# A change to a kernel

A Trainium2 kernel in Tile for eight cores. Each change is traced through the code before it is run; then its result is given, and at the end why.

## The inputs

From the reference program:

~~~python
kernel_name = 'mk_macaron_d2_jaxref_r8_5182d2'
~~~

The reference program's inputs, by name, type and shape, before any split over the cores:

~~~text
L0_attn_hidden_states: bfloat16 [2, 1024, 256]
L0_attn_Wq: bfloat16 [256, 256]
L0_attn_Wk: bfloat16 [256, 256]
L0_attn_Wv: bfloat16 [256, 256]
L0_attn_Wo: bfloat16 [256, 256]
L0_ffn_proj1: bfloat16 [1024, 256]
L0_ffn_proj1_bias: bfloat16 [1024]
L0_ffn_proj2: bfloat16 [256, 1024]
L0_ffn_proj2_bias: bfloat16 [256]
L0_ffn_gate_w: bfloat16 [256, 8]
L1_attn_Wq: bfloat16 [2048, 256]
L1_attn_Wk: bfloat16 [512, 256]
L1_attn_Wv: bfloat16 [512, 256]
L1_attn_Wo: bfloat16 [256, 2048]
L1_attn_bo: bfloat16 [256]
L1_ffn_W1: bfloat16 [6, 1024, 256]
L1_ffn_B1: bfloat16 [6, 1024]
L1_ffn_W2: bfloat16 [6, 256, 1024]
L1_ffn_B2: bfloat16 [6, 256]
L1_ffn_LN_G: bfloat16 [5, 256]
L1_ffn_LN_B: bfloat16 [5, 256]
~~~

## The kernel

This version passes the check below.

~~~python
import numpy as np
import ml_dtypes
from contextlib import ExitStack
from concourse import mybir, bass
from concourse.masks import make_identity
dt = mybir.dt
AF = mybir.ActivationFunctionType
ALU = mybir.AluOpType
AX = mybir.AxisListType
BF = dt.bfloat16
F32 = dt.float32
EPS = 1e-5
BETA = 0.5
LO, HI = 1e-20, 1e20
def input_shard_spec():
    return {}
def _tables():
    t = np.arange(8)[:, None] + 8 * np.arange(128)[None, :]
    p = np.arange(128)
    inv = 1.0 / (10000.0 ** (np.arange(0, 16, 2, dtype=np.float64) / 16.0))
    ang = t[:, None, :] * inv[p % 8][None, :, None]
    sgn = np.where(p % 16 < 8, -1.0, 1.0)[None, :, None]
    cs = np.concatenate([np.cos(ang), np.sin(ang) * sgn], axis=2).astype(np.float32)
    R, r = p // 16, p % 16
    q = np.arange(16)
    c = np.arange(8)
    m = (8 * r + R)[None, :, None] <= (8 * q[None, None, :] + c[:, None, None])
    neg = np.zeros((8, 128, 128), np.float32)
    for g in range(4):
        neg[:, 32 * g:32 * g + 16, :] = np.where(m, 0.0, -1e30).transpose(0, 2, 1)
    eye = np.tile((p[:, None] % 32 == q[None, :]).astype(np.float32), (8, 1, 4))
    hm = np.concatenate([p[:, None] // 16 == c[None, :], (p[:, None] // 16) % 2 == np.arange(2)[None, :]],
                        axis=1).astype(np.float32)
    key = (128 * np.arange(8)[:, None, None] + 8 * np.arange(16)[None, None, :]
           + np.arange(8)[None, :, None]).reshape(-1)
    full = (key[None, None, :] <= t[:, :, None]).astype(ml_dtypes.bfloat16)
    f32 = np.concatenate([cs, np.tile(hm, (8, 1, 1))], axis=2)
    keep = np.repeat(m.astype(np.float32), 4, axis=2)
    b16 = np.concatenate([neg, eye, keep], axis=2).astype(ml_dtypes.bfloat16)
    tab = np.concatenate([f32, np.ascontiguousarray(b16).view(np.float32)], axis=2)
    return np.ascontiguousarray(tab), full
def kernel(tc, ins, outs):
    nc = tc.nc
    out = outs[0]
    V, S, G, T = nc.vector, nc.scalar, nc.gpsimd, nc.tensor
    tab_np, full_np = _tables()
    tab_d = nc.inline_tensor(tab_np, name="tables")
    full_d = nc.inline_tensor(full_np, name="full_mask")
    GRP = [list(range(8))]
    with tc.sbuf_pool(name="const", bufs=1) as cp, \
            tc.sbuf_pool(name="work", bufs=2) as wp, \
            tc.psum_pool(name="psum", bufs=1) as pp, \
            tc.manual_schedule(engines={mybir.EngineType.Pool, mybir.EngineType.PE, mybir.EngineType.SP,
                                        mybir.EngineType.Activation, mybir.EngineType.DVE}):
        ab = {"es": ExitStack()}
        def banks(nm):
            ab["es"].close()
            ab["es"] = ExitStack()
            ab["pool"] = ab["es"].enter_context(tc.psum_pool(name=nm, bufs=1))
        def A(shape):
            return ab["pool"].tile(shape, F32, name="A", tag="A", bufs=4)
        def A2():
            return ab["pool"].tile([128, 2, 512], F32, name="AA", tag="AA", bufs=2)
        banks("psA0")
        def Y(shape, dtype=F32):
            if "spare" in ab:
                return A(shape)
            return pp.tile(shape, dtype, name="Y", tag="Y", bufs=2)
        def TP(shape, dtype=BF):
            return pp.tile(shape, dtype, name="T", tag="T", bufs=2)
        def W(shape, dtype, tag, bufs=2):
            return wp.tile(shape, dtype, name=tag, tag=tag, bufs=bufs)
        es0 = ExitStack()
        ap0 = es0.enter_context(tc.sbuf_pool(name="a0", bufs=1))
        pida = nc.scalar.partition_id()
        def wT(src, kt, cols, nm, pool=cp, eng=None):
            t_ = pool.tile([128, kt, cols], BF, name=nm)
            (eng or nc.sync).dma_start_transpose(out=t_[:], in_=src[:, :])
            return t_
        vecg = ap0.tile([20, 128], BF, name="vecg")
        nc.sync.dma_start(out=vecg[0:10], in_=ins["L1_ffn_LN_G"].rearrange("n (a p) -> (n a) p", p=128))
        nc.sync.dma_start(out=vecg[10:20], in_=ins["L1_ffn_LN_B"].rearrange("n (a p) -> (n a) p", p=128))
        b2p = cp.tile([128, 256], BF, name="b2p")
        nc.sync.dma_start(out=b2p[:], in_=ins["L0_ffn_proj2_bias"][:].partition_broadcast(128))
        xb = ap0.tile([128, 2, 256], BF, name="xb")
        Xv = ins["L0_attn_hidden_states"].rearrange("b (p j) d -> j p b d", j=8)
        nc.scalar.dma_start(out=xb[:], in_=Xv[bass.ds(pida, 1)].rearrange("j p b d -> (j p) b d"))
        wz = ap0.tile([128, 512], BF, name="wz")
        V.memset(wz[:], 0.0)
        p1r = cp.tile([128, 1024], BF, name="p1r")
        V.memset(p1r[:], 0.0)
        nc.scalar.dma_start(out=p1r[0:1, :], in_=ins["L0_ffn_proj1_bias"].rearrange("(a p) -> a p", a=1))
        tab = cp.tile([128, 394], F32, name="tab")
        nc.scalar.dma_start(out=tab[:], in_=tab_d[bass.ds(pida, 1)].rearrange("j p f -> (j p) f"))
        cs = tab[:, 0:256].rearrange("p (a f) -> p a f", a=2)
        hm = tab[:, 256:266]
        mneg = tab[:, 266:330].bitcast(BF)
        eye = tab[:, 330:362].bitcast(BF).rearrange("p (h q) -> p h q", q=16)
        keep = tab[:, 362:394].bitcast(BF)
        def table(func):
            S.preload_act_table(func)
        table(AF.Gelu)
        p1T = wT(ins["L0_ffn_proj1"], 2, 1024, "p1T")
        p2T = wT(ins["L0_ffn_proj2"], 8, 256, "p2T")
        b1r = ap0.tile([128, 1024], BF, name="b1r")
        V.memset(b1r[:], 0.0)
        nc.sync.dma_start(out=b1r[0:6, :], in_=ins["L1_ffn_B1"][:, :])
        wkT = wT(ins["L0_attn_Wk"], 2, 256, "wkT", ap0)
        wvT = wT(ins["L0_attn_Wv"], 2, 256, "wvT", ap0)
        wqT = wT(ins["L0_attn_Wq"], 2, 256, "wqT", ap0)
        W1T = [wT(ins["L1_ffn_W1"][i], 2, 1024, f"W1T{i}") for i in range(2)]
        idn = cp.tile([128, 128], BF, name="idn")
        make_identity(nc, idn[:])
        nhalf = cp.tile([128, 1], F32, name="nhalf")
        G.memset(nhalf[:], -0.5)
        ones = cp.tile([128, 1], F32, name="ones")
        G.memset(ones[:], 1.0)
        stl = [cp.tile([128, 9], F32, name=f"st{k}") for k in range(4)]
        for k in range(4):
            V.memset(stl[k][:, 6:8], 0.0)
            V.memset(stl[k][:, 8:9], 256.0 * EPS)
        def warm(n, lhsT=None):
            for _ in range(n):
                T.matmul(out=A([128, 512])[:], lhsT=wz[:, 0:128] if lhsT is None else lhsT, rhs=wz[:],
                         start=True, stop=True)
        warm(13)
        onr = cp.tile([128, 128], BF, name="onr")
        V.memset(onr[:], 1.0)
        cnt = [0]
        x0 = [xb[:, 0, :], xb[:, 1, :]]
        xt = [[cp.tile([128, 256], F32, name=f"x{k}_{b}")[:] for b in range(2)] for k in range(3)]
        nh1 = [cp.tile([128, 256], BF, name=f"nh1_{b}") for b in range(2)]
        nb1 = [cp.tile([128, 256], BF, name=f"nb1_{b}") for b in range(2)]
        nbs = cp.tile([128, 256], BF, name="nbs")
        h1t = cp.tile([128, 8, 128], BF, name="h1t")
        def ln_stat(src, to=None):
            st = stl[cnt[0] % 4]
            cnt[0] += 1
            mv, rs = to or (W([128, 2], F32, "mv", 4), W([128, 1], F32, "rs", 4))
            V.bn_stats(out=st[:, 0:6], in_=src)
            V.bn_aggr(out=mv[:], in_=st[:])
            G.tensor_tensor(out=rs[:], in0=mv[:, 1:2], in1=nhalf[:], op=ALU.pow)
            return mv, rs
        def ln_norm(src, mv, rs, nh=None):
            if nh is None:
                nh = W([128, 256], BF, "nh", 4)
            V.tensor_scalar(out=nh[:], in0=src, scalar1=mv[:, 0:1], scalar2=rs[:],
                            op0=ALU.subtract, op1=ALU.mult)
            return nh
        def ln_hat(src, nh=None):
            return ln_norm(src, *ln_stat(src), nh)
        def to_T(nh, dst):
            evac(trans(nh), dst, None)
        def evac(tp, dst=None, off=BETA):
            if dst is None:
                dst = W([128, 2, 128], BF, "nT")[:]
            if off is None:
                V.tensor_copy(out=dst, in_=tp[:])
            else:
                V.tensor_scalar(out=dst, in0=tp[:], scalar1=off, scalar2=None, op0=ALU.add)
            return dst
        def trans(nh):
            tp = TP([128, 2, 128])
            for k in range(2):
                T.transpose(out=tp[:, k, :], in_=nh[:, k * 128:(k + 1) * 128], identity=idn[:])
            return tp
        def mm1(nT, w1, brow=None, hT=None, hook=None):
            if hT is None:
                hT = W([128, 8, 128], BF, "hT", 3)
            for half in range(2):
                ps = A([128, 4, 128])
                for j in range(4):
                    hc = half * 4 + j
                    hs = slice(hc * 128, (hc + 1) * 128)
                    for k in range(2):
                        T.matmul(out=ps[:, j, :], lhsT=w1[:, k, hs], rhs=nT[:, k, :],
                                 start=k == 0, stop=k == 1 and brow is None)
                    if brow is not None:
                        T.matmul(out=ps[:, j, :], lhsT=brow[:, hs], rhs=onr[:], start=False, stop=True)
                if half == 0 and hook is not None:
                    hook()
                for j in range(0, 4, 2):
                    S.activation(out=hT[:, 4 * half + j:4 * half + j + 2, :], in_=ps[:, j:j + 2, :], func=AF.Gelu)
            return hT
        def mm2a(hT, w2, nb, y=None):
            y = Y([128, 256]) if y is None else y
            T.matmul(out=y[:], lhsT=idn[:], rhs=nb, start=True, stop=False)
            for hc in range(4):
                T.matmul(out=y[:], lhsT=hT[:, hc, :], rhs=w2[:, hc, :], start=False, stop=False)
            return y
        def mm2b(y, hT, w2):
            for hc in range(4, 8):
                T.matmul(out=y[:], lhsT=hT[:, hc, :], rhs=w2[:, hc, :], start=False, stop=hc == 7)
        st_ = [{}, {}]
        GAP = []
        def ready(t):
            d = st_[t]
            d["nT"] = evac(trans(d["nh"]), None, d["off"])
            if d.get("nbl") is not None:
                d.pop("nbl")()
        def half_step(t, w1, w2, post, other=None):
            d = st_[t]
            hT = mm1(d["nT"], w1, p1r if w1 is p1T else None)
            y = mm2a(hT, w2, d["nb"])
            if other is not None:
                other()
            mm2b(y, hT, w2)
            post(t, y)
        def post_mid(i, nh_out=None, nb_out=None):
            def f(t, y, st=None):
                d = st_[t]
                mv, rs = st or ln_stat(y[:])
                yc = W([128, 256], BF, "yc")
                V.tensor_scalar(out=yc[:], in0=y[:], scalar1=mv[:, 0:1], scalar2=None, op0=ALU.subtract)
                nh = W([128, 256], BF, "nh", 4) if nh_out is None else nh_out[t]
                V.tensor_scalar(out=nh[:], in0=yc[:], scalar1=rs[:], scalar2=None, op0=ALU.mult)
                nb = W([128, 256], BF, "nb", 4) if nb_out is None else nb_out[t]
                V.tensor_tensor(out=nb[:], in0=nh[:], in1=G_b[:, i, :], op=ALU.mult)
                if GAP:
                    GAP.pop(0)()
                d.update(nh=nh, nb=nb[:], off=BETA)
                add = lambda: G.tensor_tensor(out=nb[:], in0=nb[:], in1=LB1[:, i, :], op=ALU.add)
                if nb_out is None:
                    d["nbl"] = add
                else:
                    add()
            return f
        def start1(t, src, nh_out=None, nb_out=None, st=None):
            d = st_[t]
            nh = ln_norm(src, *(st or ln_stat(src)), nh_out)
            nb = W([128, 256], BF, "nb", 4) if nb_out is None else nb_out
            V.tensor_tensor(out=nb[:], in0=nh[:], in1=B2_0[:], op=ALU.add)
            d.update(nh=nh, nb=nb[:], off=BETA)
        def resid(dst, src):
            def f(t, y):
                V.scalar_tensor_tensor(out=dst[t], in0=y[:], scalar=0.5, in1=src[t], op0=ALU.mult, op1=ALU.add)
            return f
        def then(f, g):
            def h(t, y):
                f(t, y)
                g(t)
            return h
        def start0(t, src):
            d = st_[t]
            d.update(nh=ln_hat(src), nb=b2p[:], off=None)
        def flag_sum(sums, n):
            ok = W([128, n], F32, "ok", 1)
            V.tensor_scalar(out=ok[:], in0=sums, scalar1=LO, scalar2=None, op0=ALU.is_gt)
            V.scalar_tensor_tensor(out=ok[:], in0=sums, scalar=HI, in1=ok[:], op0=ALU.is_lt, op1=ALU.mult)
            okr = W([128, 1], F32, "okr", 1)
            V.tensor_reduce(out=okr[:], in_=ok[:], axis=AX.X, op=ALU.add)
            return okr
        def flag_reduce(okr):
            f = TP([1, 1], F32)
            T.matmul(out=f[:], lhsT=okr[:], rhs=ones[:], start=True, stop=True)
            fi = W([1, 1], dt.int32, "fi", 1)
            V.tensor_copy(out=fi[:], in_=f[:])
            return fi
        def load_flag(fi, n):
            _, (v,) = nc.values_load_multi_w_load_instructions(
                fi[:], min_val=0, max_val=n * 128, skip_runtime_bounds_check_because="a count of n*128 flags")
            return v
        def safe_head(fp, scale, nd):
            sm, p, pt, qf, kf, vf = (fp[k] for k in ("sm", "p", "pt", "qf", "kf", "vf"))
            for half in range(2):
                ps = A([128, 512])
                sl = slice(half * 512, half * 512 + 512)
                T.matmul(out=ps[:], lhsT=qf, rhs=kf[:, sl], start=True, stop=True)
                V.tensor_tensor(out=sm[:, sl], in0=ps[:], in1=m01[:, sl], op=ALU.mult)
            V.tensor_tensor(out=sm, in0=sm, in1=fp["mneg"], op=ALU.add)
            mx = W([128, 1], F32, "mx", 1)
            V.tensor_reduce(out=mx[:], in_=sm, axis=AX.X, op=ALU.max)
            V.tensor_scalar(out=sm, in0=sm, scalar1=mx[:], scalar2=None, op0=ALU.subtract)
            S.activation(out=p, in_=sm, func=AF.Exp, scale=scale)
            for half in range(2):
                tp = TP([128, 4, 128])
                for j in range(4):
                    T.transpose(out=tp[:, j, :], in_=p[:, (half * 4 + j) * 128:(half * 4 + j + 1) * 128],
                                identity=idn[:])
                V.tensor_copy(out=pt[:, half * 4:half * 4 + 4, :], in_=tp[:])
            c = Y([128, nd + 1])
            for kb in range(8):
                T.matmul(out=c[:], lhsT=pt[:, kb, :], rhs=vf[:, kb, :], start=kb == 0, stop=kb == 7)
            rc = W([128, 1], F32, "rcf", 1)
            V.reciprocal(out=rc[:], in_=c[:, nd:nd + 1])
            return c, rc
        def scratch(t0, t1, t2, t3, nd):
            fp = {"sm": t0.bitcast(F32), "kf": t1[:, 0:1024], "mneg": t1[:, 1024:2048],
                  "p": t2[:, 0:1024], "pt": t2[:, 1024:2048].rearrange("p (k f) -> p k f", f=128),
                  "qf": t3[:, 0:128], "cf": t3[:, 128:256],
                  "vf": t3[:, 256:256 + 8 * (nd + 1)].rearrange("p (k f) -> p k f", k=8)}
            V.tensor_scalar(out=fp["mneg"], in0=m01[:], scalar1=1.0, scalar2=3e38,
                            op0=ALU.subtract, op1=ALU.mult)
            return fp
        ap = ap0
        KG = ap.tile([128, 2, 8, 2, 128], BF, name="KG")
        VG = ap.tile([128, 2, 8, 272], BF, name="VG")
        P0 = [ap.tile([128, 16, 128], BF, name=f"P0_{k}") for k in range(8)]
        va = [ap.tile([128, 16, 17], BF, name=f"va{b}") for b in range(2)]
        kT = [ap.tile([128, 2, 128], BF, name=f"kT{b}") for b in range(2)]
        nTa = [ap.tile([128, 2, 128], BF, name=f"nTa{b}") for b in range(2)]
        qe = ap.tile([128, 2, 2, 2, 128], BF, name="qe")
        KB = ap.tile([128, 2, 2, 8, 8, 16], BF, name="KB")
        sums0 = ap.tile([128, 2, 16], F32, name="sums0")
        ctx0 = ap.tile([128, 2, 256], BF, name="ctx0")
        wkR = ap.tile([128, 2, 256], BF, name="wkR")
        wqR = ap.tile([128, 2, 256], BF, name="wqR")
        for b in range(2):
            G.memset(va[b][:, :, 16:17], 1.0)
        for kb in range(1, 6):
            G.memset(P0[kb][:, :, 0:16 * kb], 0.0)
        xa = xt[0]
        def rot(dst, src, f=G.tensor_copy):
            d4 = dst[:].rearrange("p k (h t e) -> p (k h) t e", t=2, e=8)
            s4 = src[:].rearrange("p k (h t e) -> p (k h) t e", t=2, e=8)
            for tw in range(2):
                f(out=d4[:, :, tw, :], in_=s4[:, :, 1 - tw, :])
        gT = cp.tile([128, 2, 6], F32, name="gT")
        lT = cp.tile([128, 2, 6], F32, name="lT")
        Lm = ap0.tile([128, 12, 128], BF, name="Lm")
        sel = ap0.tile([128, 6, 128], BF, name="sel")
        def prep_vec():
            gps = TP([128, 20])
            T.transpose(out=gps[:], in_=vecg[:], identity=idn[:20, :20])
            V.memset(gT[:, :, 0:1], 1.0)
            V.memset(lT[:, :, 0:1], -1.0 / 256.0)
            for k in range(2):
                V.tensor_copy(out=gT[:, k, 1:6], in_=gps[:, k:10:2])
                V.scalar_tensor_tensor(out=lT[:, k, 1:6], in0=gps[:, 10 + k:20:2], scalar=1.0 / BETA,
                                       in1=gT[:, k, 1:6], op0=ALU.mult, op1=ALU.subtract)
            V.tensor_scalar(out=lT[:, :, 1:6], in0=lT[:, :, 1:6], scalar1=1.0 / 256.0, scalar2=None, op0=ALU.mult)
        AS = [ap0.tile([128, 2, 512], BF, name=f"AS{i}") for i in range(2)]
        def prep_pe(i, half, alloc):
            sl = slice(half * 512, half * 512 + 512)
            aps = alloc()
            for k in range(2):
                T.matmul(out=aps[:], lhsT=Lm[:, 6 * k + i, :], rhs=W1T[i][:, k, sl], start=k == 0, stop=False)
                yield None
            T.matmul(out=aps[:], lhsT=sel[:, i, :], rhs=b1r[:, sl], start=False, stop=True)
            yield aps
        def prep_dv(i, half, src):
            sl = slice(half * 512, half * 512 + 512)
            for k in range(2):
                V.scalar_tensor_tensor(out=W1T[i][:, k, sl], in0=W1T[i][:, k, sl], scalar=gT[:, k, i:i + 1],
                                       in1=src, op0=ALU.mult, op1=ALU.add)
        def prep_act(i, half, dst):
            for aps in prep_pe(i, half, lambda: A([128, 512])):
                pass
            S.copy(out=dst, in_=aps[:])
        def prep_all():
            for i in range(2, 5):
                for half in range(2):
                    for aps in prep_pe(i, half, lambda: TP([128, 512], F32)):
                        if aps is not None:
                            prep_dv(i, half, aps[:])
                        yield
        PIECES = prep_all()
        def pieces(n):
            for _ in range(n):
                next(PIECES, None)
        cosb = cs[:, 0, :].unsqueeze(1).to_broadcast([128, 2, 128])
        sinb = cs[:, 1, :].unsqueeze(1).to_broadcast([128, 2, 128])
        def rope_mm(w, wr, nT, ps):
            for i, ww in enumerate((w, wr)):
                for d in range(2):
                    for k in range(2):
                        T.matmul(out=ps[:, i * 2 + d, :], lhsT=ww[:, k, d * 128:(d + 1) * 128],
                                 rhs=nT[:, k, :], start=k == 0, stop=k == 1)
        def rope_dve(ps, dst):
            rope_add(rope_mul(ps), dst)
        def rope_add(t, dst):
            V.tensor_tensor(out=dst, in0=t[0][:], in1=t[1][:], op=ALU.add)
        def rope_mul(ps):
            t1 = W([128, 2, 128], F32, "rt1")
            t2 = W([128, 2, 128], F32, "rt2")
            V.tensor_tensor(out=t1[:], in0=ps[:, 0:2, :], in1=cosb, op=ALU.mult)
            V.tensor_tensor(out=t2[:], in0=ps[:, 2:4, :], in1=sinb, op=ALU.mult)
            return t1, t2
        start0(0, x0[0])
        ready(0)
        warm(2)
        start0(1, x0[1])
        h0 = mm1(st_[0]["nT"], p1T, p1r)
        prep_vec()
        rot(wkR, wkT)
        y0 = mm2a(h0, p2T, b2p[:])
        ready(1)
        mm2b(y0, h0, p2T)
        resid(xa, x0)(0, y0)
        ln = ln_stat(xa[0])
        V.tensor_scalar(out=sel[:], in0=idn[:, 0:6].unsqueeze(2).to_broadcast([128, 6, 128]),
                        scalar1=1.0 / (256.0 * BETA), scalar2=None, op0=ALU.mult)
        st_[0].update(nh=ln_norm(xa[0], *ln))
        h1 = mm1(st_[1]["nT"], p1T, p1r)
        rot(wqR, wqT, S.copy)
        table(AF.Exp)
        to_T(st_[0]["nh"], nTa[0][:])
        V.tensor_copy(out=Lm[:], in_=lT[:].rearrange("p k n -> p (k n)").unsqueeze(2).to_broadcast([128, 12, 128]))
        y1 = mm2a(h1, p2T, b2p[:])
        mm2b(y1, h1, p2T)
        V.scalar_tensor_tensor(out=xa[1], in0=y1[:], scalar=0.5, in1=x0[1], op0=ALU.mult, op1=ALU.add)
        lnx = ln_stat(xa[1])
        with tc.collective(replica_groups=GRP, shared_outs=[KG[:], VG[:]], sems=4) as cc:
            incs = []
            def send0(b):
                incs.append(cc.remote_dma_broadcast_einops(
                    KG[:, b], kT[b][:], remote_sem=cc.sems[2 * b], repeat="R p b f -> S p R b f"))
                n = 0
                for a in range(8):
                    n += cc.remote_dma_broadcast_einops(
                        VG[:, b, a, :], va[b][16 * a:16 * a + 16].rearrange("p h e -> p (h e)"),
                        remote_sem=cc.sems[2 * b + 1], repeat="R r f -> S (R r) f")
                incs.append(n)
            def kv0(b):
                ps = A([128, 4, 128])
                rope_mm(wkT, wkR, nTa[b], ps)
                pv = A([128, 256])[:]
                for k in range(2):
                    T.matmul(out=pv, lhsT=nTa[b][:, k, :], rhs=wvT[:, k, :], start=k == 0, stop=k == 1)
                S.copy(out=va[b][:, :, 0:16], in_=pv.rearrange("p (h e) -> p h e", e=16))
                rope_dve(ps, kT[b][:])
            def q0m(b):
                ps = A([128, 4, 128])
                rope_mm(wqT, wqR, nTa[b], ps)
                return ps
            def q0v(b, t):
                q_ = W([128, 2, 128], BF, "q")
                rope_add(t, q_[:])
                for v_ in range(2):
                    V.tensor_scalar(out=qe[:, b, :, v_, :], in0=q_[:], scalar1=hm[:, 8 + v_:9 + v_], scalar2=None,
                                    op0=ALU.mult)
            kv0(0)
            send0(0)
            qp = q0m(0)
            prep_act(0, 0, AS[0][:, 0, :])
            to_T(ln_norm(xa[1], *lnx), nTa[1][:])
            q0v(0, rope_mul(qp))
            kv0(1)
            send0(1)
            prep_act(0, 1, AS[0][:, 1, :])
            qt1 = rope_mul(q0m(1))
            for half in range(2):
                prep_act(1, half, AS[1][:, half, :])
            warm(2)
            for kb in range(6, 8):
                G.memset(P0[kb][:, :, 0:16 * kb], 0.0)
            for b in range(2):
                cc.wait_inc(cc.sems[2 * b], incs[2 * b], acquire=[KG[:, b]])
                cc.wait_inc(cc.sems[2 * b + 1], incs[2 * b + 1], acquire=[VG[:, b]])
        m01 = cp.tile([128, 1024], BF, name="m01")
        pids = nc.sync.partition_id()
        W2T = []
        for i in range(2, 6):
            W1T.append(wT(ins["L1_ffn_W1"][i], 2, 1024, f"W1T{i}"))
        woT = wT(ins["L0_attn_Wo"], 2, 256, "woT", ap0)
        B2_b = ap0.tile([128, 6, 256], BF, name="B2_b")
        nc.sync.dma_start(out=B2_b[:], in_=ins["L1_ffn_B2"][:, :].partition_broadcast(128))
        G_b = cp.tile([128, 5, 256], BF, name="G_b")
        nc.sync.dma_start(out=G_b[:], in_=ins["L1_ffn_LN_G"][:, :].partition_broadcast(128))
        LB1 = cp.tile([128, 5, 256], BF, name="LB1")
        nc.sync.dma_start(out=LB1[:], in_=ins["L1_ffn_LN_B"][:, :].partition_broadcast(128))
        for i in range(6):
            W2T.append(wT(ins["L1_ffn_W2"][i], 8, 256, f"W2T{i}"))
        wk1 = wT(ins["L1_attn_Wk"], 2, 512, "wk1")
        wv1 = wT(ins["L1_attn_Wv"], 2, 512, "wv1")
        wq1 = wT(ins["L1_attn_Wq"], 2, 2048, "wq1")
        wo1 = wT(ins["L1_attn_Wo"], 16, 256, "wo1")
        nc.sync.dma_start(out=m01[:], in_=full_d[bass.ds(pids, 1)].rearrange("j p f -> (j p) f"))
        bo_b = cp.tile([128, 256], BF, name="bo_b")
        nc.sync.dma_start(out=bo_b[:], in_=ins["L1_attn_bo"][:].partition_broadcast(128))
        B2_0 = cp.tile([128, 256], BF, name="B2_0")
        xc, xd = xt[1], xt[2]
        def wo0(b, cT=None):
            if cT is None:
                cT = evac(trans(ctx0[:, b]), None, None)
            y = Y([128, 256])
            for k in range(2):
                T.matmul(out=y[:], lhsT=cT[:, k, :], rhs=woT[:, k, :], start=k == 0, stop=k == 1)
            V.tensor_tensor(out=xc[b], in0=y[:], in1=xa[b], op=ALU.add)
        SEQ = [(b, kbs) for b in range(2) for kbs in ((0,), (1,), (2,), (3,), (4, 5), (6, 7))]
        NS = len(SEQ)
        AT = {}
        def kb_copy(b):
            for d in range(2):
                V.tensor_copy(out=KB[:, b, d].rearrange("p k R r -> p R k r"),
                              in_=KG[:, b, :, d, :].rearrange("p R (k r) -> p R k r", r=16))
        def qk(s_, i):
            b, kbs = SEQ[s_]
            pa = AT[s_, i] = A2()
            off = 0
            for kb in kbs:
                n = 128 - 16 * kb
                for d in range(2):
                    for gi in range(2):
                        rows = slice(64 * i + 32 * gi, 64 * i + 32 * gi + 32)
                        T.matmul(out=pa[:, gi, off + 2 * d * n:off + 2 * d * n + 2 * n],
                                 lhsT=KB[rows, b, d, kb].rearrange("p R r -> p (R r)"),
                                 rhs=qe[rows, b, d, :, 16 * kb:128], start=d == 0 and off == 0, stop=False,
                                 skip_group_check=True)
                for gi in range(2):
                    rows = slice(64 * i + 32 * gi, 64 * i + 32 * gi + 32)
                    o_ = pa[:, gi, off:off + 4 * n].rearrange("p (h q) -> p h q", q=n)[:, :, 0:16]
                    T.matmul(out=o_, lhsT=mneg[rows, :], rhs=eye[rows], start=False, stop=True,
                             skip_group_check=True)
                off += 4 * n
            off = 0
            for kb in kbs:
                n = 128 - 16 * kb
                S.activation(out=P0[kb][:, 8 * i:8 * i + 8, 16 * kb:128].rearrange("p (g h) q -> p g h q", g=2),
                             in_=pa[:, :, off:off + 4 * n].rearrange("p g (h q) -> p g h q", q=n),
                             func=AF.Exp, scale=0.25)
                off += 4 * n
        def pv(s_, i):
            b, kbs = SEQ[s_]
            if kbs[0] == 0 and i == 0:
                if b == 1:
                    AT[b] = Y([128, 512])
                AT["C"] = AT[b]
            C = AT[b]
            for kb in kbs:
                for hp in range(8 * i, 8 * i + 8):
                    h = hp % 4 // 2 * 8 + hp // 4 * 2 + hp % 2
                    T.matmul(out=C[:, 17 * h:17 * h + 17], lhsT=P0[kb][:, hp, :],
                             rhs=VG[:, b, kb, 17 * h:17 * h + 17],
                             start=(kb == 0 and hp == 0), stop=(kb == 7 and hp == 15), skip_group_check=True)
        def fill(n):
            for _ in range(n):
                T.matmul(out=AT["C"][:, 272:512], lhsT=wz[:, 0:128], rhs=wz[:, 0:240], start=False, stop=False,
                         skip_group_check=True)
        def ctx_out(b):
            Cv = AT[b][:, 0:272].rearrange("p (h e) -> p h e", e=17)
            rc = sums0[:, b, :]
            V.reciprocal(out=rc, in_=Cv[:, :, 16])
            V.tensor_tensor(out=ctx0[:, b].rearrange("p (h e) -> p h e", e=16), in0=Cv[:, :, 0:16],
                            in1=rc.unsqueeze(2).to_broadcast([128, 16, 16]), op=ALU.mult)
        fin0 = then(resid(xd, xc), lambda t: start1(t, xd[t], nh1[t], nb1[t]))
        def front0(hook, mid, post, y0=None, ln=None):
            h0 = mm1(st_[0]["nT"], p1T, p1r, None, hook)
            mid()
            y0 = mm2a(h0, p2T, b2p[:], y0)
            mm2b(y0, h0, p2T)
            post()
            resid(xd, xc)(0, y0)
            ln = ln_stat(xd[0], ln)
            mm1(st_[1]["nT"], p1T, p1r, h1t)
            return y0, ln
        def tail0a():
            AT["c"] = evac(trans(ctx0[:, 0]), None, None)
        def tail0b():
            wo0(0, AT["c"])
            AT["ln"] = ln_stat(xc[0])
        def tail0c():
            st_[0].update(nh=ln_norm(xc[0], *AT["ln"]), nb=b2p[:], off=None)
        EXTRA = {(1, 1): lambda: kb_copy(1), (5, 1): lambda: ctx_out(0), (8, 0): tail0a, (9, 0): tail0b,
                 (9, 1): tail0c, (10, 1): lambda: ready(0)}
        NPC = (0, 0, 0, 2, 0, 2, 2, 1, 1, 1, 0, 0)
        NFL = (2, 2, 1, 0, 1, 0, 0, 1, 1, 1, 1, 0)
        for e in (T, V, S):
            e.addr_align(256, max_nops=0)
        kb_copy(0)
        q0v(1, qt1)
        banks("psB")
        qk(0, 0)
        qk(0, 1)
        AT[0] = AT["C"] = Y([128, 512])
        T.matmul(out=AT["C"][:, 272:512], lhsT=wz[:, 0:128], rhs=wz[:, 0:240], start=True, stop=False,
                 skip_group_check=True)
        fill(10)
        for i in range(2):
            for half in range(2):
                prep_dv(i, half, AS[i][:, half, :])
        for s_ in range(NS):
            if s_ + 1 < NS:
                qk(s_ + 1, 0)
                qk(s_ + 1, 1)
            for i in range(2):
                pv(s_, i)
                if (s_, i) == (5, 1):
                    fill(NFL[s_])
                if (s_, i) in EXTRA:
                    EXTRA[s_, i]()
                pieces(NPC[s_])
                if (s_, i) != (5, 1):
                    fill(NFL[s_])
        G.tensor_copy(out=B2_0[:], in_=B2_b[:, 0, :])
        G.tensor_tensor(out=LB1[:], in0=LB1[:], in1=B2_b[:, 1:6, :], op=ALU.add)
        banks("psA1")
        table(AF.Gelu)
        ctx_out(1)
        def tail1a():
            AT["c"] = evac(trans(ctx0[:, 1]), None, None)
        def tail1b():
            wo0(1, AT["c"])
            ln = ln_stat(xc[1])
            AT["ok"] = flag_sum(sums0[:].rearrange("p b h -> p (b h)"), 32)
            st_[1].update(nh=ln_norm(xc[1], *ln), nb=b2p[:], off=None)
        A5 = cp.tile([128, 2, 512], BF, name="A5")
        def tail1c():
            for half in range(2):
                prep_act(5, half, A5[:, half, :])
            ready(1)
            AT["fi"] = flag_reduce(AT["ok"])
        y0, ln0 = front0(tail1a, tail1b, tail1c)
        fi = AT["fi"]
        v = load_flag(fi, 32)
        with tc.If(v != 32 * 128, preferred_fallthrough_block=False):
            ab["spare"] = True
            fp = scratch(*[P0[k][:].rearrange("p h q -> p (h q)") for k in range(4)], 16)
            with tc.For_i(0, 2) as lb:
                with tc.For_i(0, 2) as ld:
                    V.tensor_copy(out=fp["kf"], in_=KB[:, bass.ds(lb, 1), bass.ds(ld, 1)]
                                  .rearrange("p b d k R r -> p (b d k R r)"))
                    with tc.For_i(0, 8) as lh:
                        qv = [qe[:, bass.ds(lb, 1), bass.ds(ld, 1), v_, :].rearrange("p b d q -> p (b d q)")
                              for v_ in range(2)]
                        V.tensor_tensor(out=fp["qf"], in0=qv[0], in1=qv[1], op=ALU.add)
                        V.tensor_tensor(out=fp["qf"], in0=fp["qf"],
                                        in1=hm[:, bass.ds(lh, 1)].to_broadcast([128, 128]), op=ALU.mult)
                        V.tensor_copy(out=fp["vf"], in_=VG[:, bass.ds(lb, 1), :, bass.ds((ld * 8 + lh) * 17, 17)]
                                      .rearrange("p b k e -> p (b k) e"))
                        c, rcf = safe_head(fp, 0.25, 16)
                        V.tensor_scalar(out=ctx0[:, bass.ds(lb, 1), bass.ds((ld * 8 + lh) * 16, 16)]
                                        .rearrange("p b e -> p (b e)"), in0=c[:, 0:16],
                                        scalar1=rcf[:], scalar2=None, op0=ALU.mult)
            for b in range(2):
                wo0(b)
            start0(0, xc[0])
            ready(0)
            front0(None, lambda: start0(1, xc[1]), lambda: ready(1), y0, ln0)
            del ab["spare"]
        start1(0, xd[0], nh1[0], nb1[0], ln0)
        es0.close()
        xe, xf = xt[0], xt[1]
        ap = cp
        es1 = ExitStack()
        ap = es1.enter_context(tc.sbuf_pool(name="a1", bufs=1))
        KG = ap.tile([128, 2, 8, 4, 128], BF, name="K1G")
        VG = ap.tile([128, 2, 8, 516], BF, name="V1G")
        RO, RS = [], []
        o = 0
        for kb in range(8):
            RO.append(o)
            RS.append(4 * (128 - 32 * (kb // 2)))
            o += RS[-1]
        NP = 3
        P1 = [ap.tile([128, o], BF, name=f"P1_{k}") for k in range(NP)]
        va = [ap.tile([128, 4, 129], BF, name=f"va1_{b}") for b in range(2)]
        nT2 = ap.tile([128, 2, 2, 128], BF, name="nT2")
        kT = [ap.tile([128, 4, 128], BF, name=f"k1T{b}") for b in range(2)]
        Q1 = ap.tile([128, 4, 2, 128, 4], BF, name="Q1")
        KB = ap.tile([128, 2, 4, 8, 8, 16], BF, name="KB1")
        sums1 = ap.tile([128, 8, 4], F32, name="sums1")
        cT1 = ap.tile([128, 4, 2, 128, 4], BF, name="cT1")
        def kv1(b):
            ps = A([128, 4, 128])
            for j in range(4):
                for k in range(2):
                    T.matmul(out=ps[:, j, :], lhsT=wk1[:, k, j * 128:(j + 1) * 128], rhs=nT2[:, k, b, :],
                             start=k == 0, stop=k == 1)
            V.tensor_copy(out=kT[b][:], in_=ps[:])
            pv = A([128, 4, 128])
            for k in range(2):
                T.matmul(out=pv[:], lhsT=nT2[:, k, b, :], rhs=wv1[:, k, :], start=k == 0, stop=k == 1)
            S.copy(out=va[b][:, :, 0:128], in_=pv[:])
        def q1(b, kv, eng):
            ps = A([128, 4, 128])
            for g in range(4):
                h = kv * 4 + g
                for k in range(2):
                    T.matmul(out=ps[:, g, :], lhsT=wq1[:, k, h * 128:(h + 1) * 128], rhs=nT2[:, k, b, :],
                             start=k == 0, stop=k == 1)
            eng(out=Q1[:, kv, b].rearrange("p q g -> p g q"), in_=ps[:])
        y1 = mm2a(h1t, p2T, b2p[:])
        ready(0)
        mm2b(y1, h1t, p2T)
        fin0(1, y1)
        def gap1(n):
            k, q = n % 2, n // 2
            sl = slice(q * 256, q * 256 + 256)
            V.scalar_tensor_tensor(out=W1T[5][:, k, sl], in0=W1T[5][:, k, sl], scalar=gT[:, k, 5:6],
                                   in1=A5[:].rearrange("p h f -> p (h f)")[:, sl], op0=ALU.mult, op1=ALU.add)
            if n < 2 * NP:
                for kb in range(1 + 4 * (n % 2), 5 + 4 * (n % 2), 2):
                    G.memset(P1[n // 2][:, RO[kb]:RO[kb] + 64], 0.0)
        fin = then(resid(xe, xd), lambda t: st_[t].update(nh=ln_hat(xe[t])))
        def blocks1(lo, hi):
            for i in range(lo, hi):
                pf = post_mid(i) if i < 5 else fin
                half_step(0, W1T[i], W2T[i], pf, lambda: ready(1))
                half_step(1, W1T[i], W2T[i], pf,
                          (lambda: ready(0)) if i < 5 else (lambda: to_T(st_[0]["nh"], nT2[:, :, 0, :])))
        GAP.extend(lambda n=n: gap1(n) for n in range(8))
        blocks1(0, 2)
        for b in range(2):
            G.memset(va[b][:, :, 128:129], 1.0)
        with tc.collective(replica_groups=GRP, shared_outs=[KG[:], VG[:]], sems=4) as cc:
            incs = []
            def send1(b):
                incs.append(cc.remote_dma_broadcast_einops(
                    KG[:, b], kT[b][:], remote_sem=cc.sems[2 * b], repeat="R p b f -> S p R b f"))
                n = 0
                for a in range(8):
                    n += cc.remote_dma_broadcast_einops(
                        VG[:, b, a, :], va[b][16 * a:16 * a + 16].rearrange("p h e -> p (h e)"),
                        remote_sem=cc.sems[2 * b + 1], repeat="R r f -> S (R r) f")
                incs.append(n)
            blocks1(2, 6)
            table(AF.Exp)
            kv1(0)
            send1(0)
            q1(0, 0, S.copy)
            q1(0, 1, S.copy)
            to_T(st_[1]["nh"], nT2[:, :, 1, :])
            kv1(1)
            send1(1)
            q1(0, 2, S.copy)
            q1(0, 3, V.tensor_copy)
            q1(1, 0, S.copy)
            q1(1, 1, S.copy)
            for b in range(2):
                cc.wait_inc(cc.sems[2 * b], incs[2 * b], acquire=[KG[:, b]])
                cc.wait_inc(cc.sems[2 * b + 1], incs[2 * b + 1], acquire=[VG[:, b]])
        def wo1a(b, lo, hi, y=None):
            if y is None:
                y = Y([128, 256])
            for h in range(lo, hi):
                T.matmul(out=y[:], lhsT=cT1[:, h // 4, b, :, h % 4], rhs=wo1[:, h, :],
                         start=h == 0, stop=h == 15)
            return y
        def wo1f(b):
            xp = W([128, 256], F32, "xp")
            V.tensor_tensor(out=xp[:], in0=xe[b], in1=bo_b[:], op=ALU.add)
            y = wo1a(b, 0, 16)
            V.tensor_tensor(out=xf[b], in0=y[:], in1=xp[:], op=ALU.add)
        def kb1(u):
            b, kv = divmod(u, 4)
            V.tensor_copy(out=KB[:, b, kv].rearrange("p k R r -> p R k r"),
                          in_=KG[:, b, :, kv, :].rearrange("p R (k r) -> p R k r", r=16))
        def qk1(u, kb):
            b, kv = divmod(u, 4)
            n = 4 * (128 - 16 * kb)
            ps = A([128, 512])[:, 0:n]
            T.matmul(out=ps, lhsT=KB[:, b, kv, kb].rearrange("p R r -> p (R r)"),
                     rhs=Q1[:, kv, b, 16 * kb:128, :], start=True, stop=True)
            o = RO[kb] + 64 * (kb % 2)
            S.activation(out=P1[u % NP][:, o:o + n], in_=ps, func=AF.Exp)
            eng = V if u < 2 else G
            if kb % 2 == 1 and kb < 7:
                d = P1[u % NP][:, RO[kb - 1]:RO[kb - 1] + 2 * (RS[kb] + 64)] \
                    .rearrange("p (a f) -> p a f", a=2)[:, :, 0:64]
                eng.tensor_tensor(out=d, in0=d, in1=keep.unsqueeze(1).to_broadcast([128, 2, 64]), op=ALU.mult)
            elif kb >= 6:
                d = P1[u % NP][:, o:o + 64]
                eng.tensor_tensor(out=d, in0=d, in1=keep, op=ALU.mult)
        CT = {}
        def pv1(u, m, lo, hi):
            b, kv = divmod(u, 4)
            if m % 2 == 0 and lo == 0:
                CT[m // 2] = Y([128, 2, 129])
            C = CT[m // 2]
            for kb in range(lo, hi):
                o = RO[kb] + (m - kb // 2) * 128
                T.matmul(out=C[:, m % 2, :], lhsT=P1[u % NP][:, o:o + 128], rhs=VG[:, b, kb, 129 * kv:129 * kv + 129],
                         start=kb == 0, stop=kb == 2 * m + 1)
        def ev1(u, mm):
            if mm == 0:
                CT["x", u] = W([128, 4, 128], BF, "ctx1")
            C = CT[mm]
            rc = sums1[:, u, 2 * mm:2 * mm + 2]
            V.reciprocal(out=rc, in_=C[:, :, 128])
            V.tensor_tensor(out=CT["x", u][:, 2 * mm:2 * mm + 2, :], in0=C[:, :, 0:128],
                            in1=rc.unsqueeze(2).to_broadcast([128, 2, 128]), op=ALU.mult)
        def tr1(u, mm):
            b, kv = divmod(u, 4)
            if mm == 0:
                CT["t"] = TP([128, 4, 128])
            tp = CT["t"]
            for m in range(2 * mm, 2 * mm + 2):
                T.transpose(out=tp[:, m, :], in_=CT["x", u][:, m, :], identity=idn[:])
            if mm == 1:
                V.tensor_copy(out=cT1[:, kv, b].rearrange("p q g -> p (q g)"),
                              in_=tp[:].rearrange("p m f -> p (m f)"))
        PV = {0: ((0, 0, 2),), 1: ((1, 0, 4),), 2: ((2, 0, 3),), 3: ((2, 3, 6),), 4: ((3, 0, 3),), 5: ((3, 3, 6),),
              6: ((3, 6, 8),), 7: ()}
        def step1(u, kb):
            if 0 <= u < 8:
                for a in PV[kb]:
                    pv1(u, *a)
                if kb == 1:
                    ev1(u, 0)
                if kb == 6:
                    ev1(u, 1)
                if kb == 5:
                    tr1(u, 0)
            if kb == 2 and 0 <= u - 1 < 7:
                tr1(u - 1, 1)
        T.addr_align(256, 128, max_nops=0)
        for e in (V, S):
            e.addr_align(256, max_nops=0)
        kb1(0)
        for u in range(8):
            for kb in range(8):
                qk1(u, kb)
                step1(u - 1, kb)
                if kb == 2 and u + 1 < 8:
                    kb1(u + 1)
                if u == 0 and kb in (1, 3):
                    q1(1, 2 + kb // 2, V.tensor_copy)
                if u == 5 and kb == 3:
                    wo1f(0)
                if u == 6 and kb == 1:
                    AT["ln"] = ln_stat(xf[0])
                if u == 6 and kb == 5:
                    start1(0, xf[0], st=AT["ln"])
                if u == 7 and kb == 3:
                    ready(0)
        table(AF.Gelu)
        for kb in range(8):
            step1(7, kb)
        xp1 = W([128, 256], F32, "xp")
        V.tensor_tensor(out=xp1[:], in0=xe[1], in1=bo_b[:], op=ALU.add)
        yw = wo1a(1, 0, 12)
        tr1(7, 1)
        h0 = mm1(st_[0]["nT"], W1T[0], None, None, lambda: wo1a(1, 12, 16, yw))
        def front1(mid, h0, post, y0=None, ln=None):
            mid()
            y0 = mm2a(h0, W2T[0], st_[0]["nb"], y0)
            mm2b(y0, h0, W2T[0])
            post()
            ln = ln_stat(y0[:], ln)
            mm1(st_[1]["nT"], W1T[0], None, h1t)
            return y0, ln
        def mid1():
            V.tensor_tensor(out=xf[1], in0=yw[:], in1=xp1[:], op=ALU.add)
            ln = ln_stat(xf[1])
            AT["ok"] = flag_sum(sums1[:].rearrange("p b h -> p (b h)"), 32)
            nh = ln_norm(xf[1], *ln)
            V.tensor_tensor(out=nbs[:], in0=nh[:], in1=B2_0[:], op=ALU.add)
            st_[1].update(nh=nh, nb=nbs[:], off=BETA)
        def post1():
            ready(1)
            AT["fi"] = flag_reduce(AT["ok"])
        y0, ln0 = front1(mid1, h0, post1)
        fi = AT["fi"]
        v = load_flag(fi, 32)
        with tc.If(v != 32 * 128, preferred_fallthrough_block=False):
            ab["spare"] = True
            fp = scratch(*[P1[k][:, 0:2048] for k in range(3)], KG[:, 0].rearrange("p a b c -> p (a b c)"), 128)
            with tc.For_i(0, 2) as lb:
                with tc.For_i(0, 4) as lk:
                    V.tensor_copy(out=fp["kf"], in_=KB[:, bass.ds(lb, 1), bass.ds(lk, 1)]
                                  .rearrange("p b d k R r -> p (b d k R r)"))
                    V.tensor_copy(out=fp["vf"], in_=VG[:, bass.ds(lb, 1), :, bass.ds(lk * 129, 129)]
                                  .rearrange("p b k e -> p (b k) e"))
                    with tc.For_i(0, 4) as lg:
                        V.tensor_copy(out=fp["qf"], in_=Q1[:, bass.ds(lk, 1), bass.ds(lb, 1), :, bass.ds(lg, 1)]
                                      .rearrange("p k b q g -> p (k b q g)"))
                        c, rcf = safe_head(fp, 1.0, 128)
                        V.tensor_scalar(out=fp["cf"], in0=c[:, 0:128], scalar1=rcf[:], scalar2=None, op0=ALU.mult)
                        tp = TP([128, 128])
                        T.transpose(out=tp[:], in_=fp["cf"], identity=idn[:])
                        V.tensor_copy(out=cT1[:, bass.ds(lk, 1), bass.ds(lb, 1), :, bass.ds(lg, 1)]
                                      .rearrange("p k b q g -> p (k b q g)"), in_=tp[:])
            for b in range(2):
                wo1f(b)
            start1(0, xf[0])
            ready(0)
            front1(lambda: start1(1, xf[1], None, nbs), mm1(st_[0]["nT"], W1T[0]), lambda: ready(1), y0, ln0)
            del ab["spare"]
        es1.close()
        esf = ExitStack()
        fpool = esf.enter_context(tc.sbuf_pool(name="fin", bufs=1))
        ob = [fpool.tile([128, 256], BF, name=f"ob{b}") for b in range(2)]
        OG = [fpool.tile([128, 8, 256], BF, name=f"OG{b}") for b in range(2)]
        ov = out.rearrange("b (p j) d -> b p j d", j=8)
        with tc.collective(replica_groups=GRP, shared_outs=[OG[0][:], OG[1][:]], sems=2) as cc:
            post_mid(0)(0, y0, ln0)
            y1 = mm2a(h1t, W2T[0], nbs[:])
            ready(0)
            mm2b(y1, h1t, W2T[0])
            post_mid(0)(1, y1)
            for i in range(1, 6):
                pf = post_mid(i) if i < 5 else resid([o_[:] for o_ in ob], xf)
                half_step(0, W1T[i], W2T[i], pf, lambda: ready(1))
                half_step(1, W1T[i], W2T[i], pf, (lambda: ready(0)) if i < 5 else None)
            for b in range(2):
                inc = cc.remote_dma_broadcast_einops(OG[b][:], ob[b][:], remote_sem=cc.sems[b],
                                                     repeat="R p f -> S p R f")
                cc.wait_inc(cc.sems[b], inc, acquire=[OG[b][:]])
                (nc.sync if b == 0 else nc.scalar).dma_start(out=ov[b], in_=OG[b][:])
        esf.close()
        ab["es"].close()
~~~

## The check

Each version is built for the chip and then run in the instruction-level simulator with its race detector on. The run must end, and the outputs must be finite and agree with the reference within bounds. A version can fail by a data race, a semaphore race, a deadlock, NaN or inf, wrong values, a read of memory that it has not written, or a refusal by the build. The simulator fills memory that was never written with NaN and refuses most reads of bytes that still belong to an earlier tile. Tile gives a tile its slot at its first write; tiles of one tag take their slots in the order in which the code first writes them, while other ready work may be reordered; a deadlock over slots is found when the kernel is built.

## Change 1, to the kernel above

~~~diff
--- before.py
+++ after.py
@@ -838,8 +838,10 @@
             V.tensor_tensor(out=nbs[:], in0=nh[:], in1=B2_0[:], op=ALU.add)
             st_[1].update(nh=nh, nb=nbs[:], off=BETA)
         def post1():
+            warm(2)
             ready(1)
             AT["fi"] = flag_reduce(AT["ok"])
+            warm(1)
         y0, ln0 = front1(mid1, h0, post1)
         fi = AT["fi"]
         v = load_flag(fi, 32)
~~~

### Trace

1. The diff has one hunk, in `post1`. `warm(2)` is added ahead of `ready(1)`, and `warm(1)` after `flag_reduce(AT["ok"])`. Each `warm` trip issues one matmul, with lhsT `wz[:, 0:128]` and rhs `wz[:]`, into a fresh `A([128, 512])`. Touched: PSUM tag "A" (4 slots), the PE queue, and the SBUF tile `wz`. No semaphore is named.

2. PSUM side. `A` takes its tile from `ab["pool"]`. The last pool opened before this point is `banks("psA1")`, and it is closed only by the final `ab["es"].close()`. A [128, 512] fp32 tile is 2048 bytes, one bank. Two Y, two T and four A banks make 8, so no bank is added.

3. Do the added tiles deadlock the A tag? Before `post1`, `h0 = mm1(...)` takes two A tiles, each read by Gelu activations. `warm(2)` takes two more and `warm(1)` another. Then `mm1(st_[1]["nT"], W1T[0], None, h1t)` takes two. The warm tiles have no reader, so each is free after its own matmul. The first `h0` tile's slot is freed by activations that depend only on earlier PE work, and `mm2b(y0, h0, ...)` ahead of `post1` already waits on all of `hT`. No cycle forms.

4. Accumulation: each warm matmul has `start=True, stop=True`, which clears the bits of its own bank. Open groups at that time: `y0` is closed by `stop=hc == 7`, and `yw` by h == 15 in the hook. Both lie in Y banks anyway. The results of warm are read by nobody, so numbers cannot change through PSUM.

5. Operands: `wz` is bf16, 128 by 512, legal for the moving operand (512 columns) and for the stationary one (128 columns). Shape and dtype raise nothing.

6. Who owns the bytes of `wz` at this point? The tile is `wz = ap0.tile([128, 512], BF, name="wz")`, and `ap0 = es0.enter_context(tc.sbuf_pool(name="a0", bufs=1))`. It is written once, by `V.memset(wz[:], 0.0)`, near the start.

7. The pool closes with `es0.close()`, directly after `start1(0, xd[0], nh1[0], nb1[0], ln0)`. That comes before the second attention. `post1` is called from `front1(mid1, h0, post1)`, long after it.

8. Is there another `wz`, or a rebinding of `warm`? `ap` is rebound to `cp` and then to the "a1" pool, but `wz` is assigned only once and `warm` defined only once. The default `lhsT is None` selects `wz`, so both operands are the closed pool's tile.

9. Did any earlier use come after the close? `warm(13)`, `warm(2)` before `start0(1, ...)`, `warm(2)` in the first collective, and the `fill` calls all precede `es0.close()`. The added calls are the first uses after it.

10. What lies there now? Pool "a1" opens after the close, and its first tile is `KG` "K1G": 2 * 8 * 4 * 128 * 2 = 16384 bytes per partition. In a0, `vecg` (256 bytes) and `xb` (1024 bytes) come ahead of `wz` (1024 bytes). If a1 starts where a0 did, which the printed lines do not fix, `wz` falls near the front of K1G. K1G has been filled by the remote broadcasts of `send1`. Whatever the exact address, the read goes through a tile whose pool has given its bytes up, and nothing rewrites `wz` as zeros.

11. Could it surface as a value error or a race instead? The products land in unread A tiles, so outputs would stay the same. If ordering against the new owner is lost, `send1`'s writes are behind `cc.wait_inc` already, while later writes into that space (`scratch` on `KG[:, 0]`, then pool "fin") might lack an edge to the PE read. That is only possible, whereas the stale read is certain. A refusal at build time for using a released tile is also conceivable, and the printed lines do not settle it.

12. Ranking: the first `warm` matmul in `post1` reads `wz` after its pool was closed and its space handed to a1, on every schedule. PSUM slots, bits and operands are sound. The forecast is a refused read of bytes that belong to another tile, with a build refusal or a race as the less likely forms.

Verdict before the run: it reads memory that it has not written, or goes out of bounds (chance of passing: 4 in 100).

### Result

The version deadlocked.

~~~text
concourse.bass_interp.DeadlockException: Deadlock detected!
Core 0, ins I-1499, BassTilePoolBoundary (release boundary of pool a0) from kernel.py::632 deadlocked waiting for instruction I-2912, InstMatmult from kernel.py::124 to complete in instruction I-1499
Core 0, ins I-1499, BassTilePoolBoundary (release boundary of pool a0) from kernel.py::632 deadlocked waiting for instruction I-2899, InstMatmult from kernel.py::124 to complete in instruction I-1499
Core 0, ins I-1500, BassTilePoolBoundary (alloc boundary of pool a1) from kernel.py::636 deadlocked waiting for instruction I-1499, BassTilePoolBoundary (release boundary of pool a0) from kernel.py::632 to complete in instruction I-1500
Core 0, ins I-1590, InstMemset from kernel.py::684 deadlocked waiting for instruction I-1500, BassTilePoolBoundary (alloc boundary of pool a1) from kernel.py::636 to complete in instruction I-1590
Core 0, ins I-1591, InstMemset from kernel.py::684 deadlocked waiting for instruction I-1500, BassTilePoolBoundary (alloc boundary of pool a1) from kernel.py::636 to complete in instruction I-1591
Core 0, ins I-1591, InstMemset from kernel.py::684 deadlocked waiting for instruction I-1590, InstMemset from kernel.py::684 to start in instruction I-1591
Core 0, ins I-1626, InstTensorTensor from kernel.py::222 deadlocked waiting for instruction I-1591, InstMemset from kernel.py::684 to start in instruction I-1626
Core 0, ins I-1635, InstTensorTensor from kernel.py::142 deadlocked waiting for instruction I-1626, I
~~~

## Trying a fix

Steps 7 to 9 found it: I-1499, a0's release boundary at line 632, waits for `warm` matmuls I-2912 and I-2899 at line 124; I-1500, a1's allocation at line 636, waits for I-1499. The message is cut. Operands must outlive a0; `p1r`, in `cp`, does, without new space.

~~~diff
--- before.py
+++ after.py
@@ -120,8 +120,8 @@
             V.memset(stl[k][:, 6:8], 0.0)
             V.memset(stl[k][:, 8:9], 256.0 * EPS)
-        def warm(n, lhsT=None):
+        def warm(n, lhsT=None, rhs=None):
             for _ in range(n):
-                T.matmul(out=A([128, 512])[:], lhsT=wz[:, 0:128] if lhsT is None else lhsT, rhs=wz[:],
-                         start=True, stop=True)
+                T.matmul(out=A([128, 512])[:], lhsT=wz[:, 0:128] if lhsT is None else lhsT,
+                         rhs=wz[:] if rhs is None else rhs, start=True, stop=True)
         warm(13)
         onr = cp.tile([128, 128], BF, name="onr")
@@ -839,8 +839,8 @@
             st_[1].update(nh=nh, nb=nbs[:], off=BETA)
         def post1():
-            warm(2)
+            warm(2, p1r[:, 0:128], p1r[:, 0:512])
             ready(1)
             AT["fi"] = flag_reduce(AT["ok"])
-            warm(1)
+            warm(1, p1r[:, 0:128], p1r[:, 0:512])
         y0, ln0 = front1(mid1, h0, post1)
         fi = AT["fi"]
~~~

All three added matmuls now read `p1r`, which `V.memset` and the bias load wrote early and nothing rewrites, so a0's release has no later reader. Keeping `wz` in `cp` instead would add 1024 bytes beside a1, and the printed tiles come to within about 700 bytes of 208 KiB. The products are finite and unread, and four A slots still rotate in PE order behind the Gelu reads. A slot problem hidden by the first deadlock is the remaining small risk. Chance of passing: 92 in 100.

The patched version passed the check.

The run confirms that the late `warm` matmuls pass the check once their operands outlive a0; the patched version was not run on a chip. The patch cures the fault for the check and keeps all three matmuls in place. It gives up only the all-zero operands: row 0 of `p1r` holds bias values, and the products stay unread. By the try's own count, 1024 more bytes in `cp` would exceed the roughly 700 bytes left beside a1; that was counted, not run.

## Why change 1 failed

A pool's release waits for every access to its tiles; the message shows this rule. What the tries leave open is why the release can never come. The memsets I-1590 and I-1591 wait for a1's allocation, and behind them on the Pool engine wait the add in `post_mid` (line 222) and the `pow` in `ln_stat` (line 142).

The code closes the chain: the normalization in `post_mid` needs that `pow`, and the transposes on the PE need the normalized tile. `tc.manual_schedule` lists the PE, so the added matmuls stay behind those transposes and behind the second attention, which reads a1 tiles such as `KB` and `P1`. The release thus waits for work that itself waits for the release. Before the change, every use of `wz` stood ahead of `es0.close()`, so nothing held the release behind a1's work.

On a chip. The build stops while the instructions are being ordered, so no program exists and nothing reaches a chip.

The trace in hindsight. Steps 6 to 9 found the use that matters, and in step 9 `fill` and the earlier `warm` calls do precede the close, as stated. Step 10 went wrong with "whose pool has given its bytes up", and step 12 built "on every schedule" on it. Both assumed that `es0.close()` frees the bytes at that point in the code. A release is an ordered event, so the late matmuls hold it back and the stale read cannot occur. Placing that release ahead of a1's allocation, and the matmuls behind a1's work, would have shown the cycle.

Step 3 asked about deadlock only for the A tag and not for the pool. Step 11 considered a build refusal and a race, but not a deadlock, and its "the stale read is certain" is false for the same reason as step 10. Steps 2 to 5 hold for PSUM and the operand shapes, and the patched version, which keeps the three matmuls, passes.

To carry over. When an added call uses a helper's default tile, find that tile's pool and where it closes. A use after the close, behind work on a pool that takes over the space, holds back the release and can close a cycle instead of reading stale bytes.
